# A change to a kernel

A Trainium2 kernel in raw Bass for eight cores. Each change is traced through the code before it is run; then its result is given, and at the end why.

## The inputs

The reference program's inputs, by name, type and shape, before any split over the cores:

~~~text
L0_attn_a_x: float32 [4, 512, 256]
L0_attn_a_qkv_w: float32 [16, 48]
L0_attn_a_conv_w0: float32 [8, 1, 3, 3]
L0_attn_a_conv_b0: float32 [8]
L0_attn_a_conv_w1: float32 [8, 1, 3, 3]
L0_attn_a_conv_b1: float32 [8]
L0_attn_a_proj_w: float32 [16, 16]
L0_attn_a_proj_b: float32 [16]
L0_attn_a_ln_w: float32 [16]
L0_attn_a_ln_b: float32 [16]
L0_attn_b_w_qkv: float32 [768, 256]
L0_attn_b_b_qkv: float32 [768]
L0_ffn_gate_W_packed: int32 [2048, 128]
L0_ffn_gate_scales: float32 [2048, 8]
L0_ffn_up_W_packed: int32 [2048, 128]
L0_ffn_up_scales: float32 [2048, 8]
L0_ffn_down_W_packed: int32 [256, 1024]
L0_ffn_down_scales: float32 [256, 64]
~~~

## The kernel

This version passes the check below. Parts that the changes do not touch are left out, as marked.

~~~python
from collections import namedtuple
from contextlib import ExitStack
import numpy as np
import concourse.bass as bass
from concourse import mybir
P = 128
CORES = 8
PAIR = 2
ROWS, D = 512, 256
RT = ROWS // P
OWN = ROWS // PAIR
QT = OWN // P
GRP = 32
OGRP = GRP // PAIR
KT = D // P
CH = 16
HCH = CH // 2
WIN = 8
HALVES = D // (WIN * CH)
WG = RT * HALVES
BLK = WIN * HCH
F = 2048
NCH = F // P
QB = 32
NH, HD = 16, 16
HG = P // HD
OW = 2 * HD + 1
CHUNK = 6
PR = 3
EPS = 1e-5
ROOT_BITS, ROOT_LINE, ROOT_CUBE, ROOT_LAST = 0x5F202000, 1.6808161, 0.70257502, 0.375
NEG = -1e30
X_EXP = 11
W_EXP = 12
SPLIT_BITS = 15
I_EXP = -8
WB_EXP = 6
MAX_EXP = 8
MQK, MKQ = 2 * P, P // PAIR
C_ID = 0
C_MQK = C_ID + P
C_MKQ = C_MQK + MQK
C_COS = C_MKQ + MKQ
C_SIN = C_COS + ROWS
C_ALL = C_SIN + ROWS
QK_STRIP = {1: (0, 512), 0: (512, 256)}
KQ_STRIP = {3: (0, 64), 0: (64, 256), 1: (320, 192), 2: (512, 128)}
STRIPS = 640
PAD = MKQ
SIDE = PAD + STRIPS // 2
KEYS_OF = ({0: (0, P), 1: (1, 0)}, {0: (0, 2 * P), 1: (1, P), 2: (1, 2 * P), 3: (0, 0)})
PICKED = 4
MATRICES = ("gate", "up", "down")
QUARTERS = 4
PIECE = F // QUARTERS
PIECES = ((0, 0), (1, 0), (2, 0), (0, 1), (1, 1), (2, 1), (0, 2), (1, 2), (2, 2), (0, 3), (1, 3), (2, 3))
READY = {piece: n + 1 for n, piece in enumerate(PIECES)}
EARLY = 5
SIGNALS = """
# ... lines 60 to 73 left out
LASTING = """
x_taken x_rows_in attn_b_weights_in a_back0 a_back1 codes_in0 codes_in1 codes_in2 codes_decoded codes_widened weight_lo_ready x_out_stored
""".split() + [f"scales_in{n}" for n in range(len(PIECES))]
ROW_SIGNALS = "var_ready rstd_ready xn_ready xt_ready xt_evacuated xt_lo_ready dve_chain".split()
FEED_SIGNALS = ROW_SIGNALS + """
# ... lines 79 to 81 left out
def program(nc, x, x_rows, a_qkv_blocks, a_shifted_blocks, a_proj_blocks, a_taps, a_conv_bias, a_proj_w, a_rows,
# ... lines 83 to 86 left out
    ALU = mybir.AluOpType
    ACT = mybir.ActivationFunctionType
    AX = mybir.AxisListType
    ctx = ExitStack()
    with ctx:
        def sb(name, shape, dt=f32):
            return ctx.enter_context(nc.sbuf_tensor(name, shape, dt))
        s = {}
        for name in SIGNALS + LASTING:
            s[name] = ctx.enter_context(nc.semaphore(name))
        shared = s
        def signals_of(stage, names):
            own = {name: ctx.enter_context(nc.semaphore(f"{name}_{stage}")) for name in names}
            return {**shared, **own}
# ... lines 101 to 105 left out
        cos_t = con[:, C_COS:C_COS + ROWS]
        sin_t = con[:, C_SIN:C_SIN + ROWS]
# ... lines 108 to 122 left out
        wb_hi = sb("wb_hi", [P, KT, 5, NH * HD], f16)
        wb_lo = sb("wb_lo", [P, KT, 5, NH * HD], f16)
# ... lines 125 to 144 left out
        xh, xl = (row_memory[:, (6 + n) * ROWS:(7 + n) * ROWS].bitcast(f16).rearrange("p (k r) -> p k r", k=KT)
                  for n in range(2))
# ... lines 147 to 150 left out
        PRODUCTS = 2 * WG * WIN * WIN * HCH
        CODES_AT = PRODUCTS
        QKV_AT = CODES_AT + 3 * F + 3 * F // 4
        TEMPS_AT = QKV_AT + 2 * F
# ... lines 155 to 170 left out
        banks = ctx.enter_context(nc.psum_tensor("banks", [P, 8, 512], f32))
        def bank(i, n=1):
            return banks[:, i:i + n, :].rearrange("p a b -> p (a b)")
        def chain(eng, sem):
            count = [0]
            def link(ins):
                count[0] += 1
                ins.then_inc(sem, 1)
                eng.wait_ge(sem, count[0])
            return link
        def ln_gather(s, dve, link, tiles):
            for j in tiles:
                ins = nc.vector.bn_aggr(mv[:, j, :], stats[:, j, :])
            link(ins)
            here = slice(tiles[0], tiles[-1] + 1)
            nc.vector.tensor_scalar(veps[:, here], mv[:, here, 1], EPS, 2.0 ** (-2 * X_EXP), ALU.add, ALU.mult
                                    ).then_inc(s["var_ready"], 1)
        def end_stats(dve, link, n):
            for j in range(n * QT, (n + 1) * QT):
                dve.wait_ge(first_feed["f_done"], j + 1)
                ins = nc.vector.bn_stats(stats[:, j, :], X[:, j, :])
            link(ins)
            ln_gather(second_rows, dve, link, range(n * QT, (n + 1) * QT))
        def ln_root(s, pool, tiles, n=0):
            pool.wait_ge(s["var_ready"], n + 1)
            here = slice(tiles[0], tiles[-1] + 1)
            nc.gpsimd.tensor_tensor(rstd[:, here], veps[:, here], half_neg[:, here], ALU.pow).then_inc(s["rstd_ready"], 1)
        def ln_apply(s, dve, src, tiles, n=0):
            dve.wait_ge(s["rstd_ready"], n + 1)
            for j in tiles:
                nc.vector.tensor_scalar(xn[:, j, :], src[:, j, :], mv[:, j, 0:1], rstd[:, j:j + 1],
                                        ALU.subtract, ALU.mult).then_inc(s["xn_ready"], 1)
        def keep_clock(o, count):
            for _ in range(count):
                nc.tensor.matmul(o, w_hi[0][:, F - P:F], w_hi[0][:, F - ROWS:F], start=True, stop=True)
        def turned_bank(n, kt):
            return bank((6, 4)[n] + kt)
        def transpose_rows(s, pe, columns, tiles, n=0):
            for j in tiles:
                pe.wait_ge(s["xn_ready"], j + 1)
                for kt in range(KT):
                    ins = nc.tensor.transpose(turned_bank(n, kt)[:, j * P:(j + 1) * P], columns(xn[:, j, :], kt), ident)
            ins.then_inc(s["xt_ready"], 1)
# ... lines 214 to 233 left out
        R = 3
# ... lines 235 to 238 left out
        LAG = 2
# ... lines 240 to 258 left out
        def wb_piece(w, n):
            return w.rearrange("p k n -> p (k n)")[:, n * D * KT:(n + 1) * D * KT]
        wb_parts = [w[:].rearrange("p k w n -> p k (w n)") for w in (wb_hi, wb_lo)]
        def window_view(t, br, which=None):
            v = t[:, :, which, :] if which is not None else t.rearrange("p a b c -> p a (b c)")
            v = v.rearrange("p a (b c) -> p a b c", c=HCH)
            return v if br == 0 else v.rearrange("p a b c -> p b a c")
        def by_channel(br, g):
            if br:
                return tuple(qk_cols[:, w, g] for w in range(2))
            return tuple(qkv_rows[:, g, w, :].rearrange("p (c t) -> p c t", t=WIN) for w in range(2))
        def by_token(br, which):
            if br:
                return v_cols[:, :, which, :].rearrange("p a (t c) -> p t a c", c=HCH)
            return qkv_rows[:, :, 2 + which, :].rearrange("p g (t c) -> p g t c", c=HCH)
        SIGN_LOW, SIGN_HIGH = 0x08080808, -0x7F7F7F80
        SMALL = 0x1C1C1C1C
# ... lines 276 to 291 left out
        def widen_codes(act, n):
            act.wait_ge(s["codes_decoded"], n + 1)
            if n >= 2:
                act.wait_ge(s["weight_lo_ready"], n - 1)
            nc.scalar.activation(mag[n % 2][:], mag8[n % 2][:].bitcast(f8), ACT.Copy, scale=2.0 ** FLOAT8_EXP
                                 ).then_inc(s["codes_widened"], 1)
        def piece_of(w, n):
            m, c2 = PIECES[n]
            if m < 2:
                return w[m][:].rearrange("p (k f) -> p k f", k=KT)[:, :, c2 * PIECE:(c2 + 1) * PIECE]
            return w[m][:, 2 * c2 * PIECE:2 * (c2 + 1) * PIECE].rearrange("p (c e h) -> p e c h", e=2, h=D)
# ... lines 303 to 318 left out
        LATE_AT = dict(zip(range(2, NCH), range(EARLY, len(PIECES))))
        WB_AT, WB_PIECES = NCH - 6, 5
        HALVED = {0: (0, 1, 2, 3), 3: (1, 2, 3)}
        def halved_by(stage, n):
            return sum(len(HALVED.get(t, ())) for t in range(stage)) + HALVED[stage].index(n) + 1
        def halve(dve, stage):
            for n in HALVED[stage]:
                dve.wait_ge(s["a_product"], WG * stage + 2 * n + 2)
                lower, upper = (prod[stage % 2][:, x * HCH // 2:(x + 1) * HCH // 2, 2 * n:2 * n + 2].rearrange(
                    "p c g b -> p c (g b)") for x in range(2))
                nc.vector.tensor_tensor(lower, lower, upper, ALU.add).then_inc(s["a_halved"], 1)
# ... lines 330 to 349 left out
        def second_half(t, f, m):
            return t[BLK:].rearrange("p f (i a r) -> p f a i r", a=WIN, r=4)[:, f, 4 * m:4 * m + 4]
        def second_turned(f, m):
            return bank(6 + m)[BLK:].rearrange("p (a f i r) -> p f a i r", f=2, i=16, r=4)[:, f]
        def add_attention(dve, n):
            dve.wait_ge(s["x_rows_in"], 16)
            dve.wait_ge(s[f"a_back{n}"], 16 * QT)
            for j in range(n * QT, (n + 1) * QT):
                nc.vector.tensor_tensor(X[:, j], X[:, j], a_back[:, j], ALU.add).then_inc(s["x_taken"], 1)
        def prepare():
            def sync(sp):
                def load_scale(n):
                    m, c2 = PIECES[n]
                    cols = slice(c2 * PIECE, (c2 + 1) * PIECE)
                    sp.dma_start(scale[m][:, 2 * cols.start:2 * cols.stop],
                                 split_scales[m][:, 2 * cols.start:2 * cols.stop].unsqueeze(1).broadcast_to(
                                     [D // QB, QB // 2, 2 * PIECE])).then_inc(s[f"scales_in{n}"], 16)
                def attn_a(dst, src):
                    sp.dma_start(dst, src).then_inc(s["attn_a_weights_in"], 16)
                for j in range(RT):
                    sp.dma_start(X[:, j], x[0, j * P:(j + 1) * P]).then_inc(s[f"a_x_in{j}"], 16)
# ... lines 371 to 398 left out
                for j in range(RT):
                    dst = scratch[:, j * P * CH:(j + 1) * P * CH].rearrange("c (p w) -> p c w", w=CH)
                    sp.wait_ge(s["a_tok_ready"], j + 1)
                    sp.dma_start(dst, t4[:, j]).then_inc(s[f"a_stored{j // QT}"], 16)
                for o in range(PAIR):
                    sp.wait_ge(s[f"a_stored{o}"], 16 * QT)
                    for t in range(QT):
                        sp.dma_start(a_back[:, QT * o + t],
                                     back[t * CH // QT:(t + 1) * CH // QT, o * OGRP:(o + 1) * OGRP]
                                     ).then_inc(s[f"a_back{o}"], 16)
            def gpsimd(pool):
                nc.gpsimd.memset(half_neg[:], -0.5).then_inc(s["constants_set"], 1)
                nc.gpsimd.memset(zeros[:], 0.0).then_inc(s["constants_set"], 1)
                nc.gpsimd.memset(ones[:], 1.0).then_inc(s["constants_set"], 1)
                nc.gpsimd.memset(two_rows[:], 0.0).then_inc(s["constants_set"], 1)
                pool.wait_ge(s["constants_set"], 4)
                for n in (0, GRP):
                    nc.gpsimd.memset(two_rows[n:n + 1], 1.0).then_inc(s["constants_set"], 1)
                pool.wait_ge(s["constants_set"], 6)
                for n in range(2):
                    pool.wait_ge(s["a_var_ready"], n + 1)
                    here = slice(n * QT, (n + 1) * QT)
                    nc.gpsimd.tensor_tensor(a_rstd[:, here], a_veps[:, here], half_neg[:, here], ALU.pow
                                            ).then_inc(s["a_rstd_ready"], 1)
                pool.wait_ge(s["weight_lo_ready"], 1)
                pool.wait_ge(s["attn_a_weights_in"], 16 * 5)
                xt3 = xna[:].rearrange("p j (t c) -> p (j t) c", c=CH)
                nc.gpsimd.tensor_tensor(xt3, xt3, lb.unsqueeze(1).broadcast_to([P, RT * CH, CH]), ALU.add
                                        ).then_inc(s["a_xn_biased"], 1)
# ... lines 428 to 588 left out
            def vector(dve):
                link = chain(dve, s["dve_chain_a"])
                nc.vector.memset(w_hi[0][:, F - ROWS:F], 0.0).then_inc(s["clock_words_set"], 1)
                def taps_of(br, tap):
                    return conv[:, br, tap, :].unsqueeze(1).broadcast_to([P, WIN, HCH])
# ... lines 594 to 624 left out
                def scale_max_own():
                    dve.wait_ge(s["scale_max_turned"], 1)
                    link(nc.vector.tensor_reduce(smax_own[:], bank(3)[0:3, 0:P], AX.X, ALU.max))
                    nc.vector.tensor_scalar(smax_diag[:], ident[0:3, 0:3], smax_own[:, 0:1], None, ALU.mult
                                            ).then_inc(s["scale_max_spread"], 1)
                def take_projected():
                    dve.wait_ge(s["conv_bias_projected"], 1)
                    nc.vector.tensor_tensor(pb_, pb_, bank(5)[:, 0:CH], ALU.add).then_inc(s["conv_bias_taken"], 1)
                def centre_projection():
# ... lines 634 to 642 left out
                    for n, row in enumerate((pb_, pb_w[:])):
                        link(nc.vector.tensor_copy(bias_parts[:, n], row))
                        nc.vector.tensor_tensor(bias_parts[GRP:GRP + 1, n], row[GRP:GRP + 1], bias_parts[GRP:GRP + 1, n],
                                                ALU.subtract).then_inc(s["a_bias_ready"], 1)
                def scale_powers():
                    dve.wait_ge(s["scale_max_all"], 1)
                    nc.vector.tensor_scalar(gmax[:], bank(3)[:, P:P + 3], 1e-30, None, ALU.max
                                            ).then_inc(s["scale_max_taken"], 1)
                    dve.wait_ge(s["scale_max_taken"], 1)
                    link(nc.vector.tensor_scalar(pow2[:].bitcast(i32), gmax[:].bitcast(i32), 0x7F800000, None,
                                                 ALU.bitwise_and))
                    link(nc.vector.reciprocal(rpow2[:], pow2[:]))
                    link(nc.vector.tensor_scalar(rpow2[:], rpow2[:], 2.0 ** W_EXP, None, ALU.mult))
                def split():
                    high, low = (split_pair[:, :, x] for x in range(2))
                    link(nc.vector.tensor_tensor(raw_scales, raw_scales, rpow2[:].unsqueeze(2).broadcast_to([P, 3, P]),
                                                 ALU.mult))
                    link(nc.vector.tensor_scalar(split_part, raw_scales, 2.0 ** SPLIT_BITS + 1, None, ALU.mult))
                    link(nc.vector.tensor_tensor(low_f32, split_part, raw_scales, ALU.subtract))
                    link(nc.vector.tensor_tensor(high, split_part, low_f32, ALU.subtract))
                    nc.vector.tensor_tensor(low, raw_scales, high, ALU.subtract).then_inc(s["scales_split"], 1)
                def softmax(br):
                    s64 = score[br][:].rearrange("p g i j -> p (g i) j")
                    S = bank(br).rearrange("p (w j) -> p w j", j=WIN)
                    dve.wait_ge(s["a_summed"], 4 * (br + 1))
                    link(nc.vector.tensor_reduce(smx[br][:], S, AX.X, ALU.max))
                    nc.vector.tensor_tensor(s64, S, smx[br][:].unsqueeze(2).broadcast_to([P, WG * WIN, WIN]),
                                            ALU.subtract).then_inc(s["a_score_shifted"], 1)
                def probabilities(br):
                    s64 = score[br][:].rearrange("p g i j -> p (g i) j")
                    r = rsum[br][:].rearrange("p g i -> p (g i)")
                    dve.wait_ge(s["a_exp_ready"], br + 1)
                    link(nc.vector.tensor_reduce(r, s64, AX.X, ALU.add))
                    link(nc.vector.reciprocal(r, r))
                    nc.vector.tensor_tensor(s64, s64, r.unsqueeze(2).broadcast_to([P, WG * WIN, WIN]), ALU.mult
                                            ).then_inc(s["a_prob_ready"], 1)
                    dve.wait_ge(s["a_prob_ready"], br + 1)
# ... lines 680 to 703 left out
                TH = RT * CH // 2
                full = [P, TH, CH]
                def half_of(t, m):
                    return t[:, m * RT * D // 2:(m + 1) * RT * D // 2].rearrange("p (t c) -> p t c", c=CH)
# ... lines 708 to 751 left out
        def gate_bank(i):
            return bank((0, 1, 6)[i % 3])
        def up_bank(i):
            return bank((2, 3, 7)[i % 3])
        def feed_forward(last):
# ... lines 757 to 760 left out
            G = ROWS // rows
            NST = NCH // G
            per_bank = tiles // 2
            def down_tile(j):
                return bank(4 + j // per_bank)[:, j % per_bank * D:(j % per_bank + 1) * D]
            def sync(sp):
                if not last:
                    sp.wait_ge(s["a_summed"], 16)
                    sp.wait_ge(s["a_back1"], 16 * QT)
                    sp.dma_start(wb32, b_qkv_t.rearrange("(k p) w n -> p k (w n)", p=P)
                                 ).then_inc(s["b_weights_f32_in"], 16)
                if last:
                    sp.wait_ge(s["f_done"], tiles)
                    sp.dma_start(out.rearrange("(j p) w -> p j w", p=P), xn[:, 0:tiles]
                                 ).then_inc(s["x_out_stored"], 16)
                    sp.wait_ge(s["x_out_stored"], 16)
            def gpsimd(pool):
                for n, these in enumerate(parts):
                    ln_root(s, pool, these, n)
            def scalar(act):
# ... lines 781 to 783 left out
                for n, these in enumerate(parts):
                    act.wait_ge(s["xt_ready"], n + 1)
                    cols = slice(these[0] * P, (these[-1] + 1) * P)
                    for kt in range(KT):
                        nc.scalar.copy(xh[:, kt, cols], turned_bank(n, kt)[:, cols]).then_inc(s["xt_evacuated"], 1)
                def gelu(i):
                    act.wait_ge(s["gate_ready"], i + 1)
                    if i >= 2:
                        act.wait_ge(s["inter_ready"], i - 1)
                    nc.scalar.activation(gl[i % 2], gate_bank(i), ACT.Gelu_apprx_tanh, scale=c_ge[:, 0:1]
                                         ).then_inc(s["gelu_ready"], 1)
                def inter_hi(i):
                    act.wait_ge(s["inter_ready"], i + 1)
                    if i >= R:
                        act.wait_ge(s["down_used"], i - R + 1)
                    nc.scalar.copy(ih[i % R], inter[i % R]).then_inc(s["inter_hi_ready"], 1)
# ... lines 800 to 811 left out
            def tensor(pe):
# ... lines 813 to 818 left out
                def even_and_odd(r, kt):
                    return r.rearrange("p (m k) -> p k m", k=KT)[:, kt]
                transpose_rows(s, pe, even_and_odd, parts[0])
                keep_clock(bank(0), 1)
                def hidden(m, i, o, part=None):
                    cols = slice(0, rows) if part is None else slice(part[0] * P, (part[-1] + 1) * P)
                    for g in range(G):
# ... lines 826 to 882 left out
            def vector(dve):
                link = chain(dve, s["dve_chain"])
                def row_stats(these):
                    for j in these:
                        dve.wait_ge(s["x_taken"], j + 1)
                        ins = nc.vector.bn_stats(stats[:, j, :], X[:, j, :])
                    link(ins)
                def low_parts(n):
                    cols = slice(parts[n][0] * P, (parts[n][-1] + 1) * P)
                    for kt in range(KT):
                        dve.wait_ge(s["xt_evacuated"], KT * n + kt + 1)
                        nc.vector.tensor_tensor(xl[:, kt, cols], turned_bank(n, kt)[:, cols], xh[:, kt, cols],
                                                ALU.subtract).then_inc(s["xt_lo_ready"], 1)
                if last:
                    ln_gather(s, dve, link, parts[0])
# ... lines 898 to 914 left out
                def inter_lo(i):
                    dve.wait_ge(s["inter_hi_ready"], i + 1)
                    if i >= R:
                        dve.wait_ge(s["down_used"], i - R + 1)
                    nc.vector.tensor_tensor(il[i % R], inter[i % R], ih[i % R], ALU.subtract
                                            ).then_inc(s["inter_lo_ready"], 1)
# ... lines 921 to 941 left out
                def rows_end(j):
                    dve.wait_ge(s["down_finished"], j // per_bank + 1)
                    nc.vector.scalar_tensor_tensor((xn if last else X)[:, j], down_tile(j), c_dn[:, 0:1], X[:, j],
                                                   ALU.mult, ALU.add).then_inc(s["f_done"], 1)
# ... lines 946 to 954 left out
        va = part([P, RT, NH, OW + 1], f16)
        qf = part([P, 4, ROWS])
        rsin = part([P, 4, ROWS])
        rh = part([P, 4, ROWS], f16)
        rl = part([P, 4, ROWS], f16)
        def turn_bank(t, swap):
            if t == 3:
                return bank(5)[:, swap * OWN:(swap + 1) * OWN]
            return bank((0, 2, 6)[t] + swap)
        def turn_of(t):
            return t // 2, (0, 1, 1, 0)[t]
        def wide(which):
            return ROWS if which else OWN
        def by_core(v):
            return v.rearrange("p (o c k) -> p o c k", o=PAIR, k=OGRP)
        def in_order(v):
            return v.rearrange("p (c o k) -> p o c k", o=PAIR, k=OGRP)
        def own_rows(v):
            return v.rearrange("p (c o k) -> p o c k", o=PAIR, k=OGRP)[:, 0]
        vf = part([P, RT, NH, HD])
        pt = [part([P, 2, STRIPS // 2]) for _ in range(PR)]
        padded = part([P, 2 * PR, 2, SIDE], f16)
        ph_w, pl_w = ([padded[:, x * PR + n] for n in range(PR)] for x in range(2))
        ph, pl = ([w[:, :, PAD:] for w in ws] for ws in (ph_w, pl_w))
        nmax = sb("nmax", [P, NH * QT])
        mxh = sb("mxh", [2 * QT, 2, 2, P], f16)
        rec = sb("rec", [P, QT, CHUNK])
        osc = sb("osc", [P, QT, CHUNK, HD])
        ring = 2
        steps = NH + 2
        AHEAD = 5
        PAIRED = 4
        SHARED = 3
        halves = [range(QT), range(QT, RT)]
        PICK_ORDER = ((0, 0), (1, 0), (1, 1), (1, 2), (1, 3), (0, 2))
        def pick_bank(which, n):
            return bank(n) if which else bank(4 + n // 2)
        def max_bank(q):
            return bank(2) if q else bank(4)
        def score_base(n):
            return ring * (n % 2) if n < PAIRED else 0
        def out_bank(c):
            return bank((6, 7, 3)[c])[:, 0:QT * CHUNK * OW].rearrange("p (j n c) -> p j n c", j=QT, c=OW)
        def column_bank():
            return bank(4, 2)
        def attention_b():
            s = second_rows
            def sync(sp):
                sp.wait_ge(first_feed["down_finished"], 2)
                sp.dma_start(ks[64:67], ring_rows[0:3]).then_inc(s["b_max_row_in"], 16)
                sp.dma_start(qs[64:65], ring_rows[3:4, :, 0:OWN]).then_inc(s["b_max_row_in"], 16)
                def spill_out(t):
                    g, which = turn_of(t)
                    first = (PICKED, HG)[g]
                    rows = slice(HD * first % P, P)
                    for lo, src, ready in ((0, rh, "b_hi_ready"), (1, rl, "b_lo_ready")):
                        sp.wait_ge(s[ready], t + 1)
                        sp.dma_start(spill[which, first:HG * (g + 1), lo, :, 0:wide(which)],
                                     src[rows, t, 0:wide(which)]).then_inc(s[f"b_spilled{t}"], 16)
                def stack(t):
# ... lines 1015 to 1019 left out
                    dst = (qs, ks)[which]
                    sp.dma_start(dst[0:2 * HD, heads, :], both).then_inc(stacked, 16)
                    if which:
                        sp.dma_start(dst[2 * HD:4 * HD, heads, :], both).then_inc(stacked, 16)
                    else:
                        for c, lo in ((2, 1), (3, 0)):
# ... lines 1026 to 1032 left out
                def max_row(q):
                    max_in = s[f"b_max_in{q % 2}"]
                    if q >= 2:
                        sp.wait_ge(max_in, 32 * (q // 2))
                    for lo in range(2):
                        sp.wait_ge(s["b_max_lo"] if lo else s["b_max_hi"], q + 1)
                        sp.dma_start(qs[65 + lo:66 + lo, 2 * q:2 * q + 2, :].rearrange(
                            "o n (t r) -> o (n t) r", r=P), mxh[:, q % 2, lo, :]).then_inc(max_in, 16)
                spill_out(2)
                max_row(0)
                spill_out(3)
                stack(2)
                max_row(1)
                stack(3)
                for q in range(2, NH // 2):
                    max_row(q)
            def gpsimd(pool):
                for n in range(2):
                    ln_root(s, pool, halves[n], n)
                nc.gpsimd.memset(va[:, :, :, 2 * HD:2 * HD + 1], 1.0).then_inc(s["b_heads_set"], 1)
                nc.gpsimd.memset(padded[:, :, :, 0:PAD].rearrange("p n s c -> p (n s) c"), 0.0
                                 ).then_inc(s["b_pads_set"], 1)
                pool.wait_ge(s["b_heads_set"], 1)
                pool.wait_ge(s["b_pads_set"], 1)
                for t in range(4):
                    w = wide(turn_of(t)[1])
                    pool.wait_ge(s["b_hi_ready"], t + 1)
                    nc.gpsimd.tensor_tensor(rl[:, t, 0:w], qf[:, t, 0:w], rh[:, t, 0:w], ALU.subtract
                                            ).then_inc(s["b_lo_ready"], 1)
                for n in range(NH):
                    if n == 2:
                        pool.wait_ge(s["b_vhi_ready"], 1)
                        nc.gpsimd.tensor_tensor(va[:, :, :, HD:2 * HD], vf, va[:, :, :, 0:HD], ALU.subtract
                                                ).then_inc(s["b_vlo_ready"], 1)
                    pool.wait_ge(s["b_phi_ready"], n + 1)
                    if n >= PR:
                        pool.wait_ge(s["b_av_done"], n - PR + 1)
                    mine = slice(0, 1 if n >= NH - SHARED else 2)
                    nc.gpsimd.tensor_tensor(pl[n % PR][:, mine], pt[n % PR][:, mine], ph[n % PR][:, mine], ALU.subtract
                                            ).then_inc(s["b_plo_ready"], 1)
            def scalar(act):
# ... lines 1074 to 1079 left out
                def parts_hi(t):
                    w = wide(turn_of(t)[1])
                    act.wait_ge(s["b_rope_ready"], t + 1)
                    nc.scalar.copy(rh[:, t, 0:w], qf[:, t, 0:w]).then_inc(s["b_hi_ready"], 1)
                def max_hi(q):
                    act.wait_ge(s["b_max_t_ready"], q + 1)
                    if q >= 2:
                        act.wait_ge(s[f"b_max_in{q % 2}"], 32 * (q // 2))
                    nc.scalar.activation(mxh[:, q % 2, 0, :], max_bank(q)[0:2 * QT, 0:P], ACT.Copy,
                                         scale=2.0 ** -MAX_EXP).then_inc(s["b_max_hi"], 1)
                parts_hi(0)
                parts_hi(1)
                for k, (which, n) in enumerate(PICK_ORDER):
# ... lines 1093 to 1095 left out
                    dst = ks[0:4 * HD, n] if which else qs[0:4 * HD, n:n + 2].rearrange("p n r -> p (n r)")
                    nc.scalar.copy(dst, pick_bank(which, n)[0:4 * HD]).then_inc(s["b_picked_out"], 1)
                max_hi(0)
                parts_hi(3)
                def probabilities(n):
                    act.wait_ge(s["b_kq_ready"], n + 1)
                    if n >= PR:
                        act.wait_ge(s["b_plo_ready"], n - PR + 1)
                    nc.scalar.activation(pt[n % PR].rearrange("p s c -> p (s c)"), column_bank()[:, 0:STRIPS], ACT.Exp,
                                         scale=float(HD) ** -0.5).then_inc(s["b_exp_ready"], 1)
                def probabilities_hi(n):
                    act.wait_ge(s["b_exp_ready"], n + 1)
                    if n >= PR:
                        act.wait_ge(s["b_av_done"], n - PR + 1)
                    nc.scalar.copy(ph[n % PR], pt[n % PR]).then_inc(s["b_phi_ready"], 1)
# ... lines 1111 to 1115 left out
                act.wait_ge(s["b_v_out"], 1)
                act.wait_ge(s["b_heads_set"], 1)
                nc.scalar.copy(va[:, :, :, 0:HD], vf).then_inc(s["b_vhi_ready"], 1)
                for n in range(2, NH):
                    if n % 2 == 0 and n // 2 + 1 < NH // 2:
# ... lines 1121 to 1123 left out
            def tensor(pe):
                def by_half(r, kt):
                    return r[:, kt * P:(kt + 1) * P]
                keep_clock(bank(0), 4)
                transpose_rows(s, pe, by_half, halves[0])
                keep_clock(bank(0), 1)
                def three(o, left, right, half=None):
                    n = 0
                    for a, b_, ready in ((0, 0, "xt_evacuated"), (1, 0, None), (0, 1, "xt_lo_ready")):
                        for kt in range(KT):
                            if half is not None and ready:
                                pe.wait_ge(s[ready], KT * half + kt + 1)
                            ins = nc.tensor.matmul(o, left(a, kt), right(b_, kt),
                                                   start=n == 0, stop=n == 3 * KT - 1)
                            n += 1
                    return ins
                def project(t, swaps=(0, 1)):
                    g, which = turn_of(t)
                    for swap in swaps:
                        three(turn_bank(t, swap)[:, 0:wide(which)],
                              lambda a, kt: (wb_hi, wb_lo)[a][:, kt, 2 * which + swap, g * P:(g + 1) * P],
                              lambda a, kt: (xh, xl)[a][:, kt, :] if which else own_rows((xh, xl)[a][:, kt, :]),
                              half=t if t < 2 and swap == 0 else None).then_inc(s["b_qk_projected"], 1)
                project(0)
                transpose_rows(s, pe, by_half, halves[1], 1)
                project(1)
                project(2)
                def project_values(j):
                    three(bank(6 + j // 2)[:, (j % 2) * D:(j % 2 + 1) * D],
                          lambda a, kt: (xh, xl)[a][:, kt, j * P:(j + 1) * P],
                          lambda a, kt: (wb_hi, wb_lo)[a][:, kt, 4, :]).then_inc(s["b_v_ready"], 1)
                for k, (which, n) in enumerate(PICK_ORDER):
                    pe.wait_ge(s["b_rope_sum"], 4 if which and n >= 2 else 2)
                    w = wide(which)
                    for m in range(1 if which else 2):
                        for lo, (src, ready) in enumerate(((rh, "b_hi_ready"), (rl, "b_lo_ready"))):
                            pe.wait_ge(s[ready], 1 + which)
                            ins = nc.tensor.matmul(pick_bank(which, n)[0:4 * HD, m * w:(m + 1) * w],
                                                   picks[:, n + m, which, lo, :], src[:, which, 0:w],
                                                   start=lo == 0, stop=lo == 1)
                    ins.then_inc(s["b_picked"], 1)
                def row_scores(n):
                    if n < PICKED:
                        pe.wait_ge(s["b_picked_out"], (3, 5, 6, 6)[n])
                    if n == PICKED:
                        pe.wait_ge(s["b_stacked0"], 16 * 5)
                    if n == HG:
                        pe.wait_ge(s["b_stacked1"], 16 * 5)
                    S = bank(score_base(n), ring)
                    for k, (t, (o, w)) in enumerate(QK_STRIP.items()):
                        if n >= 2:
                            pe.wait_ge(s["b_max_taken"], QT * (n - 1 if n > PAIRED else n - 2) + k + 1)
                        nc.tensor.matmul(S[:, o:o + w], qs[0:65, n, t * P:(t + 1) * P], ks[0:65, n, 0:w],
                                         start=True, stop=False, skip_group_check=True)
                        nc.tensor.matmul(S[:, o + w - MQK:o + w], eye_bf, mask_qk,
                                         start=False, stop=True, skip_group_check=True
                                         ).then_inc(s["b_qk_ready"], 1)
                def max_turn(q):
                    pe.wait_ge(s["b_max_taken"], 2 * QT * (q + 1))
                    if q >= 2:
                        pe.wait_ge(s["b_max_lo"], q)
                    nc.tensor.transpose(max_bank(q)[0:2 * QT, 0:P],
                                        nmax[:, 2 * QT * q:2 * QT * (q + 1)], ident
                                        ).then_inc(s["b_max_t_ready"], 1)
                def column_scores(n):
                    if n:
                        pe.wait_ge(s["b_exp_ready"], n)
                    S = column_bank()
# ... lines 1192 to 1200 left out
                def values(n):
                    if n == 0:
                        pe.wait_ge(s["b_v_out"], 1)
                        pe.wait_ge(s["b_vlo_ready"], 1)
                        pe.wait_ge(s["b_pads_set"], 1)
                    pe.wait_ge(s["b_plo_ready"], n + 1)
                    if n >= NH - SHARED:
                        pe.wait_ge(s["b_plo_shared"], n - (NH - SHARED) + 1)
                    for j in range(QT):
                        o = out_bank(n // CHUNK)[:, j, n % CHUNK]
                        for t, (side, at) in KEYS_OF[j].items():
                            for x, part_ in enumerate((ph_w, pl_w)):
                                ins = nc.tensor.matmul(o, part_[n % PR][:, side, at:at + P], va[:, t, n, 0:OW],
                                                       start=t == 0 and x == 0,
                                                       stop=t == len(KEYS_OF[j]) - 1 and x == 1)
                    ins.then_inc(s["b_av_done"], 1)
                pe.wait_ge(s["b_max_row_in"], 32)
                row_scores(0)
                row_scores(1)
                pe.wait_ge(s["b_picked_out"], len(PICK_ORDER))
                project(3)
                max_turn(0)
                row_scores(2)
                row_scores(3)
                pe.wait_ge(s["b_rope_sum"], 6)
                project_values(0)
                project_values(1)
                row_scores(4)
                pe.wait_ge(s["b_rope_sum"], 8)
                column_scores(0)
                project_values(2)
                max_turn(1)
                column_scores(1)
                row_scores(5)
                project_values(3)
                row_scores(6)
                keep_clock(bank(3), 3)
                max_turn(2)
                keep_clock(bank(3), 4)
                column_scores(2)
# ... lines 1241 to 1256 left out
            def vector(dve):
                link = chain(dve, s["dve_chain"])
                def low_parts(n):
                    for kt in range(KT):
                        dve.wait_ge(s["xt_evacuated"], KT * n + kt + 1)
                        nc.vector.tensor_tensor(in_order(xl[:, kt, :])[:, n], by_core(turned_bank(n, kt))[:, n],
                                                in_order(xh[:, kt, :])[:, n], ALU.subtract
                                                ).then_inc(s["xt_lo_ready"], 1)
                ln_apply(s, dve, X, halves[0], 0)
                end_stats(dve, link, 1)
                low_parts(0)
                ln_apply(s, dve, X, halves[1], 1)
                low_parts(1)
                dve.wait_ge(s["tables_in"], 16)
                def rope_sums(t):
                    g, which = turn_of(t)
                    w = wide(which)
                    for swap, (dst, table) in enumerate(((qf, cos_t), (rsin, sin_t))):
                        dve.wait_ge(s["b_qk_projected"], 2 * t + swap + 1)
                        o, src, tab = dst[:, t, 0:w], turn_bank(t, swap)[:, 0:w], table
                        if not which:
                            tab = own_rows(table)
                            o, src = (v.rearrange("p (c k) -> p c k", k=OGRP) for v in (o, src))
                        nc.vector.scalar_tensor_tensor(o, src, bqk[:, which, swap, g:g + 1], tab,
                                                       ALU.add, ALU.mult).then_inc(s["b_rope_sum"], 1)
                def rope_add(t):
                    w = wide(turn_of(t)[1])
                    dve.wait_ge(s["b_rope_sum"], 2 * t + 2)
                    nc.vector.tensor_tensor(qf[:, t, 0:w], qf[:, t, 0:w], rsin[:, t, 0:w], ALU.add
                                            ).then_inc(s["b_rope_ready"], 1)
                def values_out(tiles):
                    for j in tiles:
                        dve.wait_ge(s["b_v_ready"], 2 * (j // 2) + 2)
                        ins = nc.vector.scalar_tensor_tensor(
                            vf[:, j],
                            bank(6 + j // 2)[:, (j % 2) * D:(j % 2 + 1) * D].rearrange(
                                "p (n c) -> p n c", c=HD), 2.0 ** -(X_EXP + WB_EXP), bv[:], ALU.mult, ALU.add)
                    if tiles[-1] == RT - 1:
                        ins.then_inc(s["b_v_out"], 1)
                for t in range(3):
                    rope_sums(t)
                    rope_add(t)
                def maxima(n):
                    for k, (t, (o, w)) in enumerate(QK_STRIP.items()):
                        dve.wait_ge(s["b_qk_ready"], QT * n + k + 1)
                        nc.vector.tensor_reduce(nmax[:, QT * n + t:QT * n + t + 1],
                                                bank(score_base(n), ring)[:, o:o + w], AX.X, ALU.max,
                                                negate=True).then_inc(s["b_max_taken"], 1)
                def max_lo(q):
                    dve.wait_ge(s["b_max_hi"], q + 1)
                    if q >= 2:
                        dve.wait_ge(s[f"b_max_in{q % 2}"], 32 * (q // 2))
                    nc.vector.scalar_tensor_tensor(mxh[:, q % 2, 1, :], max_bank(q)[0:2 * QT, 0:P], 2.0 ** -MAX_EXP,
                                                   mxh[:, q % 2, 0, :], ALU.mult, ALU.subtract
                                                   ).then_inc(s["b_max_lo"], 1)
                def rows_out(c):
                    size = min(CHUNK, NH - c * CHUNK)
                    dve.wait_ge(s["b_av_done"], c * CHUNK + size)
                    T = out_bank(c)[:, :, 0:size]
                    r, o = rec[:, :, 0:size], osc[:, :, 0:size]
                    link(nc.vector.reciprocal(r, T[:, :, :, 2 * HD]))
                    for j in range(QT):
                        ins = nc.vector.tensor_reduce(o[:, j], T[:, j, :, 0:2 * HD].rearrange(
                            "p n (x c) -> p n c x", x=2), AX.X, ALU.add)
                    link(ins)
                    link(nc.vector.tensor_tensor(o, o, r.unsqueeze(3).broadcast_to([P, QT, size, HD]), ALU.mult))
                    xo = X[:, 0:QT, c * CHUNK * HD:(c * CHUNK + size) * HD].rearrange("p j (n c) -> p j n c", c=HD)
                    link(nc.vector.tensor_tensor(xo, xo, o, ALU.add))
                maxima(0)
                maxima(1)
                dve.wait_ge(s["b_qk_projected"], 8)
                rope_sums(3)
                max_lo(0)
                rope_add(3)
                maxima(2)
                maxima(3)
                maxima(4)
                values_out(range(2))
                max_lo(1)
                maxima(5)
                values_out(range(2, RT))
                maxima(6)
                for n in range(2, NH - 2):
                    if n % 2 == 0:
                        max_lo(n // 2 + 1)
                    if n + AHEAD < NH:
                        maxima(n + AHEAD)
                rows_out(0)
                rows_out(1)
                for n in range(NH - SHARED, NH):
# ... lines 1347 to 1349 left out
                    nc.vector.tensor_tensor(pl[n % PR][:, mine], pt[n % PR][:, mine], ph[n % PR][:, mine],
                                            ALU.subtract).then_inc(s["b_plo_shared"], 1)
                rows_out(2)
                for j in range(QT):
# ... lines 1354 to 1358 left out
        with nc.Block() as block:
            @block.sync
            def _(sp):
                attention_1.sync(sp)
                feed_1.sync(sp)
                attention_2.sync(sp)
                feed_2.sync(sp)
            @block.gpsimd
            def _(pool):
                attention_1.gpsimd(pool)
                feed_1.gpsimd(pool)
                attention_2.gpsimd(pool)
                feed_2.gpsimd(pool)
            @block.scalar
            def _(act):
                attention_1.scalar(act)
                feed_1.scalar(act)
                attention_2.scalar(act)
                feed_2.scalar(act)
            @block.tensor
            def _(pe):
                attention_1.tensor(pe)
                feed_1.tensor(pe)
                attention_2.tensor(pe)
                feed_2.tensor(pe)
            @block.vector
            def _(dve):
                attention_1.vector(dve)
                feed_1.vector(dve)
                attention_2.vector(dve)
                feed_2.vector(dve)
def shape_constants(half):
    c = np.zeros((P, C_ALL), np.float32)
    i = np.arange(P)
# ... lines 1393 to 1407 left out
def head_picks():
    picks = np.zeros((P, PICKED, 2, 2, 4, HD), np.float16)
    d = np.arange(HD)
    for n in range(PICKED):
        for which, order in enumerate(((0, 1, 1, 0), (0, 1, 0, 1))):
            for c, lo in enumerate(order):
                picks[HD * n + d, n, which, lo, c, d] = 1
    return picks.reshape(P, -1)
def kernel(**inputs):
# ... lines 1417 to 1445 left out
    both = np.stack([bias[:, :, 0:2], np.roll(bias[:, :, 0:2], HD // 2, -1)])
# ... lines 1447 to 1451 left out
    def by_chunk(t):
        return t.T.reshape(-1, NCH // 2, P, 2).swapaxes(2, 3).reshape(-1, F)
    def by_pair(t, rows):
        return t.T.reshape(NCH // 2, rows, D).swapaxes(0, 1).reshape(rows, F)
    def low_bytes(t):
        t = np.ascontiguousarray(t)
        return np.ascontiguousarray(t.view(np.uint8).reshape(P, F, t.dtype.itemsize)[:, :, 0])
# ... lines 1459 to 1464 left out
    for core in range(CORES):
        b, half = divmod(core, PAIR)
# ... lines 1467 to 1474 left out
    aps = [nc.dram_tensor(f"in_{n}", v.shape, mybir.dt.from_np(v.dtype), kind="ExternalInput").ap()
           for n, v in per_core[0].items()]
    scratch = nc.dram_tensor("scratch", (CH, ROWS * CH), mybir.dt.float32, kind="Internal").ap()
    split_scales = nc.dram_tensor("split_scales", (3, D // QB, 2 * F), mybir.dt.float16, kind="Internal").ap()
    spill = nc.dram_tensor("spill", (2, NH, 2, HD, ROWS), mybir.dt.float16, kind="Internal").ap()
    out = nc.dram_tensor("out_dram", (OWN, D), mybir.dt.float32, kind="ExternalOutput").ap()
# ... lines 1481 to 1487 left out
~~~

## The check

Each version is built for the chip and then run in the instruction-level simulator with its race detector on. The run must end, and the outputs must be finite and agree with the reference within bounds. A version can fail by a data race, a semaphore race, a deadlock, NaN or inf, wrong values, a read of memory that it has not written, or a refusal by the build. The simulator fills memory that was never written with NaN and refuses most reads of bytes that still belong to an earlier tile. The race detector takes semaphore waits and drains, with what follows from them, as order. Queue order serves between TensorE's matmuls and transposes, except in the row-tile case below; on another engine it does not order a compute instruction's write after an earlier compute instruction's read, whatever the distance. It also counts as data races, when nothing orders them, two engines on one PSUM bank and 32-partition quadrant, reads included; two matmuls from different row tiles of one tiling mode into one bank and quadrant; and two Pool instructions in which different Q7 cores both read or both write the same 16 partitions, the cores being counted from each operand's start partition. A wait on an engine's compute instruction covers its earlier compute instructions. Most reads of SBUF or PSUM bytes last written under another tensor's name are refused, padding included.

## Change 1, to the kernel above

~~~diff
--- before.py
+++ after.py
@@ -992,7 +992,7 @@
         def max_bank(q):
             return bank(2) if q else bank(4)
         def score_base(n):
-            return ring * (n % 2) if n < PAIRED else 0
+            return (6, 0, 2)[n] if n < 3 else 0
         def out_bank(c):
             return bank((6, 7, 3)[c])[:, 0:QT * CHUNK * OW].rearrange("p (j n c) -> p j n c", j=QT, c=OW)
         def column_bank():
@@ -1049,12 +1049,13 @@
             def gpsimd(pool):
                 for n in range(2):
                     ln_root(s, pool, halves[n], n)
-                nc.gpsimd.memset(va[:, :, :, 2 * HD:2 * HD + 1], 1.0).then_inc(s["b_heads_set"], 1)
-                nc.gpsimd.memset(padded[:, :, :, 0:PAD].rearrange("p n s c -> p (n s) c"), 0.0
-                                 ).then_inc(s["b_pads_set"], 1)
-                pool.wait_ge(s["b_heads_set"], 1)
-                pool.wait_ge(s["b_pads_set"], 1)
-                for t in range(4):
+                for t in (0, 2, 3):
+                    if t == 2:
+                        nc.gpsimd.memset(va[:, :, :, 2 * HD:2 * HD + 1], 1.0).then_inc(s["b_heads_set"], 1)
+                        nc.gpsimd.memset(padded[:, :, :, 0:PAD].rearrange("p n s c -> p (n s) c"), 0.0
+                                         ).then_inc(s["b_pads_set"], 1)
+                        pool.wait_ge(s["b_heads_set"], 1)
+                        pool.wait_ge(s["b_pads_set"], 1)
                     w = wide(turn_of(t)[1])
                     pool.wait_ge(s["b_hi_ready"], t + 1)
                     nc.gpsimd.tensor_tensor(rl[:, t, 0:w], qf[:, t, 0:w], rh[:, t, 0:w], ALU.subtract
@@ -1143,16 +1144,25 @@
                         three(turn_bank(t, swap)[:, 0:wide(which)],
                               lambda a, kt: (wb_hi, wb_lo)[a][:, kt, 2 * which + swap, g * P:(g + 1) * P],
                               lambda a, kt: (xh, xl)[a][:, kt, :] if which else own_rows((xh, xl)[a][:, kt, :]),
-                              half=t if t < 2 and swap == 0 else None).then_inc(s["b_qk_projected"], 1)
+                              half=0 if t == swap == 0 else None).then_inc(s["b_qk_projected"], 1)
+                def project_keys(half):
+                    for swap in range(2):
+                        ins = three(in_order(turn_bank(1, swap))[:, half],
+                                    lambda a, kt: (wb_hi, wb_lo)[a][:, kt, 2 + swap, 0:P],
+                                    lambda a, kt: in_order((xh, xl)[a][:, kt, :])[:, half],
+                                    half=half if swap == 0 else None)
+                        if half:
+                            ins.then_inc(s["b_qk_projected"], 1)
                 project(0)
+                project_keys(0)
                 transpose_rows(s, pe, by_half, halves[1], 1)
-                project(1)
+                project_keys(1)
                 project(2)
                 def project_values(j):
                     three(bank(6 + j // 2)[:, (j % 2) * D:(j % 2 + 1) * D],
                           lambda a, kt: (xh, xl)[a][:, kt, j * P:(j + 1) * P],
                           lambda a, kt: (wb_hi, wb_lo)[a][:, kt, 4, :]).then_inc(s["b_v_ready"], 1)
-                for k, (which, n) in enumerate(PICK_ORDER):
+                def pick(which, n):
                     pe.wait_ge(s["b_rope_sum"], 4 if which and n >= 2 else 2)
                     w = wide(which)
                     for m in range(1 if which else 2):
@@ -1164,7 +1174,9 @@
                     ins.then_inc(s["b_picked"], 1)
                 def row_scores(n):
                     if n < PICKED:
-                        pe.wait_ge(s["b_picked_out"], (3, 5, 6, 6)[n])
+                        pe.wait_ge(s["b_picked_out"], (2, 3, 6, 6)[n])
+                    if n == 0:
+                        pe.wait_ge(s["b_rope_sum"], 6)
                     if n == PICKED:
                         pe.wait_ge(s["b_stacked0"], 16 * 5)
                     if n == HG:
@@ -1172,7 +1184,7 @@
                     S = bank(score_base(n), ring)
                     for k, (t, (o, w)) in enumerate(QK_STRIP.items()):
                         if n >= 2:
-                            pe.wait_ge(s["b_max_taken"], QT * (n - 1 if n > PAIRED else n - 2) + k + 1)
+                            pe.wait_ge(s["b_max_taken"], QT * (n - 1 if n >= PAIRED else n - 2) + k + 1)
                         nc.tensor.matmul(S[:, o:o + w], qs[0:65, n, t * P:(t + 1) * P], ks[0:65, n, 0:w],
                                          start=True, stop=False, skip_group_check=True)
                         nc.tensor.matmul(S[:, o + w - MQK:o + w], eye_bf, mask_qk,
@@ -1214,12 +1226,16 @@
                                                        start=t == 0 and x == 0,
                                                        stop=t == len(KEYS_OF[j]) - 1 and x == 1)
                     ins.then_inc(s["b_av_done"], 1)
+                for which, n in PICK_ORDER[0:4]:
+                    pick(which, n)
                 pe.wait_ge(s["b_max_row_in"], 32)
                 row_scores(0)
+                for which, n in PICK_ORDER[4:]:
+                    pick(which, n)
                 row_scores(1)
+                max_turn(0)
                 pe.wait_ge(s["b_picked_out"], len(PICK_ORDER))
                 project(3)
-                max_turn(0)
                 row_scores(2)
                 row_scores(3)
                 pe.wait_ge(s["b_rope_sum"], 6)
@@ -1266,12 +1282,12 @@
                 end_stats(dve, link, 1)
                 low_parts(0)
                 ln_apply(s, dve, X, halves[1], 1)
-                low_parts(1)
                 dve.wait_ge(s["tables_in"], 16)
-                def rope_sums(t):
+                def rope_sums(t, swaps=(0, 1)):
                     g, which = turn_of(t)
                     w = wide(which)
-                    for swap, (dst, table) in enumerate(((qf, cos_t), (rsin, sin_t))):
+                    for swap in swaps:
+                        dst, table = ((qf, cos_t), (rsin, sin_t))[swap]
                         dve.wait_ge(s["b_qk_projected"], 2 * t + swap + 1)
                         o, src, tab = dst[:, t, 0:w], turn_bank(t, swap)[:, 0:w], table
                         if not which:
@@ -1293,9 +1309,17 @@
                                 "p (n c) -> p n c", c=HD), 2.0 ** -(X_EXP + WB_EXP), bv[:], ALU.mult, ALU.add)
                     if tiles[-1] == RT - 1:
                         ins.then_inc(s["b_v_out"], 1)
-                for t in range(3):
-                    rope_sums(t)
-                    rope_add(t)
+                rope_sums(0)
+                rope_add(0)
+                low_parts(1)
+                rope_sums(1)
+                rope_add(1)
+                rope_sums(2, (0,))
+                dve.wait_ge(s["b_hi_ready"], 2)
+                dve.wait_ge(s["b_lo_ready"], 1)
+                nc.vector.tensor_tensor(rl[:, 1], qf[:, 1], rh[:, 1], ALU.subtract).then_inc(s["b_lo_ready"], 1)
+                rope_sums(2, (1,))
+                rope_add(2)
                 def maxima(n):
                     for k, (t, (o, w)) in enumerate(QK_STRIP.items()):
                         dve.wait_ge(s["b_qk_ready"], QT * n + k + 1)
@@ -1324,9 +1348,8 @@
                     link(nc.vector.tensor_tensor(xo, xo, o, ALU.add))
                 maxima(0)
                 maxima(1)
-                dve.wait_ge(s["b_qk_projected"], 8)
+                max_lo(0)
                 rope_sums(3)
-                max_lo(0)
                 rope_add(3)
                 maxima(2)
                 maxima(3)
~~~

### Trace

1. The hunks, in order.
 - `score_base`: heads 0, 1, 2 use banks 6-7, 0-1, 2-3; all later heads use 0-1. Before: 0, 2, 0, 2, then 0.
 - gpsimd: the memsets of `va` and `padded` move after t=0; t=1 leaves the Pool loop.
 - tensor: `project(1)` becomes `project_keys(0)` and `project_keys(1)`, in `in_order` column halves of banks 2 and 3.
 - picks: `pick` becomes a function; four picks come before `row_scores(0)`, two after it. The `b_picked_out` thresholds become 2, 3, 6, 6, and head 0 adds `b_rope_sum` >= 6.
 - `b_max_taken`: the condition `n > PAIRED` becomes `n >= PAIRED`.
 - `max_turn(0)` moves ahead of the wait for six picked copies and `project(3)`.
 - vector: `low_parts(1)` moves after `rope_add(0)`; `rl[:, 1]` is made on VectorE between the two swaps of t=2; `max_lo(0)` precedes `rope_sums(3)`; the wait for `b_qk_projected` >= 8 goes.

2. Banks of the turns: `turn_bank(0)` is 0, 1; t=1 is 2, 3; t=2 is 6, 7; t=3 is bank 5, both halves. `turned_bank(0, kt)` is 6, 7, and `turned_bank(1, kt)` is 4, 5. Picks: keys n=0..3 use banks 0..3; queries n=0 use 4 and n=2 use 5. `max_bank(0)` is 4, the others 2.

3. Does `project_keys(0)` read rows whose halves are ready? `in_order` views columns as (c o k) with k=16, and half o=0 is columns 0-15, 32-47 and so on, over all 512. `transpose_rows` fills contiguous tiles 0, 1 for half 0, columns 0-255. However `low_parts` writes `in_order(xl[:, kt, :])[:, n]` from `by_core(turned_bank(n, kt))[:, n]`, and `by_core` is (o c k), so contiguous half n goes to interleaved half n. The ScalarE copy of this stage is left out, but `low_parts` subtracts `in_order(xh)[:, n]`, so xh follows the same form. `project(0)` also reads `own_rows`, which is `in_order(...)[:, 0]`. The half read is the half written.

4. Operands of `three` in `project_keys`: the output is [P, 16, 16] strided, 256 columns in one bank; the right side has the same shape. Weight index `2 + swap` equals `2 * which + swap` for which=1, and columns 0:P equal g=0. The groups: half 0 starts and stops, then half 1 starts with `first_mm`, which clears the bits of the whole bank, not the data. Half 0 is finished by then, so its data stay. Swap 0 and swap 1 have different banks.

5. Waits of `project_keys`. For half 0, swap 0 waits `xt_evacuated` 1, 2 and `xt_lo_ready` 1, 2, already met by `project(0)`. For half 1, swap 0 waits 3, 4 of each; swap 1 has no wait but follows in PE order. Only half 1 increments `b_qk_projected`: two increments, giving 4 after t=1, 6 after t=2, 8 after t=3. The rope waits `2 * t + swap + 1` still agree. PE increments complete in order.

6. Cycle question for `low_parts(1)` behind `rope_add(0)`. VectorE first needs `b_qk_projected` 2 from `project(0)`, which needs `low_parts(0)` only. Then PE runs `project_keys(0)`, then the second transposes, which need `ln_apply(1)`, issued earlier. No cycle. `tables_in` is a load.

7. Banks 2 and 3 during `project_keys(0)`: earlier this was written after `xt_lo_ready` 4. Feed 1's down tiles are banks 4, 5; gate and up banks are 0, 1, 6 and 2, 3, 7. The readers of 2, 3 in feed 1 are VectorE products, before the `down` work which precedes `f_done`. VectorE's `ln_apply` in this stage comes after `end_stats` and `f_done`, and PE waits `xn_ready`, `xt_lo_ready` 2, all from VectorE after those readers. A wait covers earlier VectorE instructions. Closed.

8. Project(2) writes banks 6, 7, last read by `low_parts(0)` and the ScalarE copy; waited by `xt_evacuated` and `xt_lo_ready` 2. Closed. Banks 4, 5 (second transposes): read by `low_parts(1)` and evacuation.

9. Pool and `b_lo_ready`. Pool t=0 gives 1; VectorE waits `b_lo_ready` >= 1, then gives 2 with `rl[:, 1]`; Pool t=2 waits `b_hi_ready` 3 and gives 3. Can Pool's t=2 increment before VectorE's t=1, making 2 ambiguous? `b_hi_ready` 3 needs ScalarE's `parts_hi(2)`, which needs `b_rope_ready` 3, made by `rope_add(2)`. That instruction waits `b_rope_sum` >= 6, where the sixth is the rope_sums(2, (1,)) increment, issued after the `rl[:, 1]` subtraction on VectorE. A wait on an engine's compute instruction covers its earlier compute instructions, so the VectorE increment precedes Pool's t=2. Thresholds 1, 2, 3, 4 are met in order.

10. Does VectorE hang on `b_hi_ready` 2? `parts_hi(1)` needs `b_rope_ready` 2 from `rope_add(1)`, issued before. `b_lo_ready` 1 needs Pool t=0, which needs `b_hi_ready` 1. Closed. The operands `rl[:, 1]`, `qf[:, 1]`, `rh[:, 1]` are full [P, 512], as `wide(1)` is. `qf[:, 1]` was written by the same engine in `rope_add(1)`; `b_hi_ready` 2 follows it through ScalarE.

11. `b_heads_set` and `b_pads_set`: memsets move past Pool's wait for `b_hi_ready` 1. Consumers: ScalarE waits `b_heads_set`, PE waits `b_pads_set`. Does ScalarE write `ph` into `padded` columns disjoint from the pad? `ph` is `[:, :, PAD:]`, the memset `0:PAD`. Moving later frees memory more, not less.

12. Picks. PE waits `b_rope_sum` 2 or 4, and `ready` >= 1 + which. First four: (0,0) bank 4, (1,0) bank 0, (1,1) bank 1, (1,2) bank 2. Bank 4 was read by `low_parts(1)`, covered via `xt_lo_ready` 4. Banks 0, 1 were read by `rope_sums(0)`, covered by sum 2. Bank 2 needs sum 3 (t=1 swap 0) and n>=2 waits 4. Bank 1's pick with wait 2: rope_sums(0) swap 1 is sum 2. Closed.

13. `row_scores(0)` writes banks 6, 7, read by `rope_sums(2)`: `b_rope_sum` 6 closes it. It waits `b_picked_out` 2, the copies of (0,0) and (1,0); the query copy fills heads 0 and 1. `row_scores(1)` writes banks 0, 1 with `b_picked_out` 3, the copies of banks 0 and 1. Closed.

14. Picks (1,3) in bank 3 and (0,2) in bank 5: bank 3 was read by sum 4; bank 5 by `low_parts(1)`. `max_turn(0)` writes bank 4 after `b_max_taken` 4. Bank 4's reader was copy 1, covered by `b_picked_out` >= 2. It therefore does not need copy 6.

15. `project(3)` writes bank 5 after six copies. Does ScalarE reach copy 6? It issues parts_hi(0), parts_hi(1), then six copies, with `parts_hi(2)` somewhere in the omitted lines, then `max_hi(0)`. The sixth pick follows `row_scores(0)`, which needs `b_rope_sum` 6 and `b_max_row_in`; neither waits on a copy past 2. `row_scores(1)` needs copy 3. `max_turn(0)` needs maxima 0 and 1. No cycle.

16. `max_lo(0)` before `rope_sums(3)`: needs `b_max_hi` 1, needing `max_turn(0)` and the six copies; `project(3)` is not needed. Bank 4 is read by ScalarE then VectorE, ordered. Bank 5 from `project(3)` is different. The removed wait for 8: `rope_sums(3)` swap 0 waits only `2 * 3 + 1` = 7.

17. Is that safe in bank 5? `turn_bank(3, 0)` is columns 0-255 of bank 5, `turn_bank(3, 1)` columns 256-511. `project(3)` runs swap 0, increments to 7, and runs swap 1 into the same bank and all four quadrants. With only 7 reached, VectorE reads bank 5 while six PE matmuls still write it. The old `dve.wait_ge(s["b_qk_projected"], 8)` was the ordering. Does another wait supply it? `max_lo(0)` waits `b_max_hi` 1, which descends from `max_turn(0)`, now issued before `project(3)`; previously it came after. So nothing printed before `rope_sums(3)` swap 0 covers the second projection.

18. The read and the swap-1 matmuls are unordered: PE has no wait between swaps, as `half` is None for t=3. The Trainium skill's PSUM page states that collision is by bank and quadrant, even at disjoint columns. The PSUM hazard is certain to be unordered.

19. Remaining places. `row_scores(2)` in banks 2, 3 waits `b_max_taken` 1, 2 and `b_picked_out` 6, so copies of banks 2, 3 are done. `row_scores(3)` in 0, 1 waits up to 4, head 1's readers. `row_scores(4)` in 0, 1 waits 2 * 3 + k + 1 = 7, 8, but k=0 waits 7 while its strip (0, 512) is bank 0; head 3's t=1 read used bank 0, its t=0 read bank 1. Closed. `max_turn(1)` writes bank 2 after `b_max_taken` 8, past head 2's reads. `project_values(0)` in bank 6 follows head 0's maxima through `max_turn(0)`'s wait of 4.

20. Weighing: every examined order is closed except bank 5. The removed wait for 8 leaves `rope_sums(3)` swap 0 reading bank 5 against the swap-1 matmuls. No earlier failure appears, and the forecast is a data race there, a PSUM bank conflict.

Verdict before the run: it fails with a data race (chance of passing: 4 in 100).

### Result

The version failed with a data race.

~~~text
PsumBankConflict: PSUM bank conflict (core 0): DVE READ(banks) and the earlier PE WRITE(banks) both use PSUM bank 5, partitions 0-31, and nothing orders them: the earlier instruction is PE instruction #750 and engine DVE is only synchronized with PE instructions through #744.
Prior Instruction I-1555 :  PE Matmult out=[dt.float32@banks_set+2816:[[4096, 128], [1, 256]]] in=[dt.float16@row_memory_set+7680:[[8192, 128], [32, 16], [1, 16]], dt.float16@wb_hi_set+1664:[[2560, 128], [1, 128]]] start_tensor_calc=False stop_tensor_calc=True tile_size=(128, 128) tile_position=(0, 0)  update:S[b_qk_projected]++1
Current Instruction I-3037 : DVE TensorScalarPtr wait:S[b_qk_projected]>=7 out=[dt.float32@arena_set+8768:[[23040, 128], [1, 256]]] in=[dt.float32@banks_set+2560:[[4096, 128], [1, 256]], dt.float32@bqk_set+1:[[8, 128], [1, 1]], dt.float32@con_set+448:[[1472, 128], [32, 16], [1, 16]]] op0=AluOpType.add reverse0=False op1=AluOpType.mult reverse1=False apply_transpose=False is_tensor_scalar_addr=False is_scalar_tensor_tensor=True is_tensor_tensor_scan=False negate_second_output=False  update:S[b_rope_sum]++1
~~~

## Trying a fix

Step 17 found this: DVE I-3037 waits only for `b_qk_projected` >= 7, which covers PE through #744, and reads bank 5 while #750, the last swap-1 matmul, is unordered. A wait for 8 must return before `rope_sums(3)`; turns 0 to 2 have a bank per swap.

~~~diff
--- before.py
+++ after.py
@@ -1350,4 +1350,5 @@
                 maxima(1)
                 max_lo(0)
+                dve.wait_ge(s["b_qk_projected"], 8)
                 rope_sums(3)
                 rope_add(3)
~~~

Eight increments mean that both swaps of `project(3)` have finished, so VectorE reads bank 5 after its last write. `project(3)` needs the six picked copies and nothing that VectorE issues after `max_lo(0)`, so no cycle arises, and the new order of `max_lo(0)` stays. The count still ends at 8. The remaining risk is a later fault in the new bank rotation or in left-out lines; the printed waits appear to cover it. Chance of passing: 90 in 100.

The patched version passed the check.

The pass confirms that the wait for 8 cures the conflict and that the kept reordering runs without a cycle; the patched version was not run on a chip. It gives up only the overlap of swap 0's read with swap 1's matmuls, which one bank does not allow. "must return" is too strong: a PE wait for `b_rope_sum` >= 7 between the swaps could also order them. The six ScalarE copies are printed between `parts_hi(1)` and `max_hi(0)`, but three lines before each copy's destination, where its waits would stand, are left out.

## Why change 1 failed

The deciding rule stands in the Trainium skill's PSUM page and in the check: two engines on one bank and quadrant collide, at disjoint columns too. Before the change, `dve.wait_ge(s["b_qk_projected"], 8)` protected the read. By that page a chip would be harmed if the accesses overlap: error 1004 and wrong data in the colliding read. Not run on a chip.

The trace in hindsight. Steps 17 and 18 decided it, and they hold.

Step 7 is false in "earlier this was written after `xt_lo_ready` 4" as to bank 2: before the change, swap 0 of `project(1)` issued its first four matmuls after `xt_evacuated` 3 and 4, and came to the `xt_lo_ready` waits only for its last two. It is loose in "`ln_apply` in this stage comes after `end_stats`": each half's `ln_apply` waits through `rstd_ready` for its own half's statistics, but the first `ln_apply` is printed before `end_stats(dve, link, 1)`. `low_parts(0)` does follow that call, so the `xt_lo_ready` wait for 2 still covers it. Its account of the earlier readers of banks 2 and 3 rested on left-out feed lines, and the ScalarE copy of step 3 and the place of `parts_hi(2)` in step 15 on left-out lines too.

The patched version keeps the other reordered lines and passed, so under the checker the doubts of steps 9, 15 and 19 are settled.

To carry over. When a change deletes a wait or moves PE work, check for two matmul groups that share a bank and a 32-partition quadrant: another engine's read of the first group's columns must also be ordered after the second group's last matmul, unless that whole group is ordered after the read.
